# A change to a kernel

A Trainium2 kernel in Tile. Each change is traced through the code before it is run; then its result is given, and at the end why.

## The kernel

This version passes the check below. Parts that the changes do not touch are left out, as marked.

~~~python
from contextlib import ExitStack
import numpy as np
import concourse.bass as bass
import concourse.tile as tile
from concourse import mybir
from concourse._compat import with_exitstack
from concourse.masks import make_identity
F32 = mybir.dt.float32
I32 = mybir.dt.int32
AF = mybir.ActivationFunctionType
ALU = mybir.AluOpType
AX = mybir.AxisListType
PSUM = bass.MemoryType.PSUM
P = 128
D = 256
# ... lines 16 to 21 stand in the diff
    NB = a["x"].shape[0]
    NT = 2 * NB
    const = ctx.enter_context(tc.tile_pool(name="const", bufs=1))
    xp = ctx.enter_context(tc.tile_pool(name="xp", bufs=1))
    hp = ctx.enter_context(tc.tile_pool(name="hp", bufs=2))
    sp = ctx.enter_context(tc.tile_pool(name="sp", bufs=2))
    wp = ctx.enter_context(tc.tile_pool(name="wp", bufs=3))
    def weights(name):
        return wp.tile([P, 8192], F32, tag="w", name=name)
    def load_rows(w, at, name):
        c, e = a[name].shape[0] // P, a[name].shape[1]
        dst = w[:, at : at + c * e].rearrange("p (c e) -> p c e", c=c)
        nc.sync.dma_start(out=dst, in_=a[name].rearrange("(c p) e -> p c e", p=P))
        return dst
    def load_attention(which):
        w = weights(f"w_{which}")
        at = {n: load_rows(w, 2048 * i, f"{which}_{n}") for i, n in enumerate(("wv", "wq", "wk", "wo"))}
        return [at[n] for n in ("wq", "wk", "wv", "wo")]
    def load_const(name, shape, src, queue=nc.sync):
        t = const.tile(shape, F32, tag=name, name=name)
        queue.dma_start(out=t, in_=src)
        return t
    xs = []
# ... lines 45 to 56 left out
    dram = ctx.enter_context(tc.tile_pool(name="dram", bufs=1, space=bass.MemoryType.DRAM))
    def ctx_rows(b, pool, bufs=2):
# ... lines 59 to 63 left out
    ident = const.tile([P, P], F32, tag="ident", name="ident")
# ... lines 65 to 67 left out
    nc.gpsimd.affine_select(
        out=cneg, in_=cneg, compare_op=ALU.is_ge, fill=NEG, base=0,
        pattern=[[-1, P]], channel_multiplier=1,
    )
    tri3 = const.tile([P, 3, P], F32, tag="tri3", name="tri3")
    nc.gpsimd.memset(tri3, 1.0)
    for i in (0, 2):
        nc.gpsimd.affine_select(
            out=tri3[:, i, :], in_=tri3[:, i, :], compare_op=ALU.is_ge, fill=0.0, base=0,
            pattern=[[1, P]], channel_multiplier=-1,
# ... lines 78 to 115 left out
        on = "v" if eng is nc.vector else "g"
# ... lines 117 to 146 left out
    def transposed(h, psum, tag, **kw):
        ps = psum.tile([P, 2, S], F32, tag=tag, name="ps_hT", **kw)
        for c in range(2):
            for t in range(2):
                nc.tensor.transpose(
                    ps[:, c, t * P : (t + 1) * P], h[:, t, c * P : (c + 1) * P], ident
                )
        return ps
    def two_k(ps, lhsT, rhs):
        for c in range(2):
            nc.tensor.matmul(ps, lhsT=lhsT(c), rhs=rhs(c), start=(c == 0), stop=(c == 1))
    def out_proj(b, psum, zT, wo, n):
        po = psum.tile([P, 2, D], F32, tag="mm", name="po")
        for t in range(2):
            for c in range(n):
                nc.tensor.matmul(
                    po[:, t, :], lhsT=zT(c)[:, t * P : (t + 1) * P], rhs=wo(c),
                    start=(c == 0), stop=(c == n - 1),
                )
        nc.vector.tensor_tensor(xs[b], xs[b], po, ALU.add)
    def staggered(steps):
        live = []
        steps = iter(steps)
        while True:
# ... lines 171 to 182 stand in the diff
                rows = slice(64 * j, 64 * j + 64)
                nc.tensor.matmul(
                    sc[:, j, at : at + ks], lhsT=qk[rows, 0, qs], rhs=qk[rows, 1, 0:ks],
                    start=True, stop=True,
                )
        blocks = sc[:, :, 0:384].rearrange("p j (a k) -> p j a k", a=3)
        nc.vector.tensor_tensor(
# ... lines 190 to 197 stand in the diff
            for j in range(2):
                nc.scalar.activation(
                    pr[:, j, sl], sc[:, j, sl], AF.Exp, bias=nmx[:, qt, j : j + 1],
# ... lines 201 to 206 stand in the diff
                ALU.mult,
            )
        return pr
    def pair_T(psum, tag, bufs, pT, blocks, copy):
        tr = psum.tile([P, 512], F32, tag=tag, name="tr", bufs=bufs)
        for src, at in blocks:
            nc.tensor.transpose(tr[:, at : at + P], src, ident)
        copy(pT, tr[:, 0 : P * len(blocks)])
    def causal_pair_av(av, v, pT):
        for j in range(2):
            nc.tensor.matmul(
                av[64 * j : 64 * j + 64, :], lhsT=v(0, j), rhs=pT[:, j, 0:S],
                start=True, stop=False,
            )
        for j in range(2):
            nc.tensor.matmul(
                av[64 * j : 64 * j + 64, P:S], lhsT=v(1, j), rhs=pT[:, j, S:384],
# ... lines 224 to 227 left out
    def context4(b, pool, mm, wk, wv, kt, vt, cpool=None):
        ct = ctx_rows(b, cpool or pool, 3 if cpool else 2)
        yield
        ps = mm([P, 2, S], "ps_k4")
# ... lines 232 to 237 left out
        ps = mm([P, 2, D], "ps_v4")
# ... lines 239 to 244 left out
    def fill(gens, n, ahead=1):
        for _ in range(n):
            while gens and next(gens[0], 0) == 0:
                gens.pop(0)
                if len(gens) > ahead:
                    next(gens[ahead])
    rt_stack = ctx.enter_context(ExitStack())
    rt = rt_stack.enter_context(tc.tile_pool(name="rt", bufs=1, side="right"))
    NSLOT = 8 * NB * S
    gates = rt.tile([P, NT, 2], F32, tag="gates", name="gates")
    hots = rt.tile([P, NT, 2, 8], F32, tag="hots", name="hots")
    slots = rt.tile([P, NT, 2], F32, tag="slots", name="slots")
    rows = rt.tile([P, NT, 2], I32, tag="rows", name="rows")
    count = rt.tile([P, 8], F32, tag="count", name="count")
    first = rt.tile([P, 8], F32, tag="first", name="first")
    num = rt.tile([P, NT], F32, tag="num", name="num")
    ones = rt.tile([P, P], F32, tag="ones", name="ones")
    nc.gpsimd.memset(count, 0.0)
    for e in range(8):
        nc.gpsimd.memset(first[:, e : e + 1], float(e * NB * S - 1))
    nc.gpsimd.iota(rows, pattern=[[P, NT], [0, 2]], base=0, channel_multiplier=1)
    nc.vector.tensor_copy(num, rows[:, :, 0])
# ... lines 267 to 272 stand in the diff
        pool = st.enter_context(tc.tile_pool(name="s01", bufs=2))
        psum = st.enter_context(tc.tile_pool(name="p01", bufs=2, space=PSUM))
        nw = pool.tile([P, D], F32, tag="nw", name="nw", bufs=1)
        nc.sync.dma_start(out=nw, in_=a["m_nw"].partition_broadcast(P))
        gw = pool.tile([P, 2, 8], F32, tag="gw", name="gw", bufs=1)
        nc.sync.dma_start(out=gw, in_=a["m_gw"].rearrange("(c p) e -> p c e", p=P))
        b2 = pool.tile([8, D], F32, tag="b2", name="b2", bufs=1)
        nc.sync.dma_start(out=b2, in_=a["m_b2"])
        bo0 = pool.tile([P, D], F32, tag="bo0", name="bo0", bufs=1)
        nc.sync.dma_start(out=bo0, in_=a["a0_bo"].partition_broadcast(P))
        zero = pool.tile([P, NSLOT // P], F32, tag="zT", name="zero", bufs=8)
        nc.gpsimd.memset(zero, 0.0)
# ... lines 285 to 287 left out
        def mm_tile(shape, name):
            return psum.tile(shape, F32, tag="mm", name=name, bufs=4)
# ... lines 290 to 305 left out
            hTs[l, b] = hp.tile([P, 2, S], F32, tag="hT", name="hT")
# ... lines 307 to 316 left out
        def project(l, b, hp, i):
# ... lines 318 to 320 left out
                    mm_tile([P, 2, S], "ps_qk"),
                    pool.tile([P, 2, S], F32, tag="qk", name="qk", bufs=2),
                )
            ps, qk = qks[l, b, hp]
# ... lines 325 to 337 left out
        def scores(l, b, hp):
            _, qk = qks.pop((l, b, hp))
# ... lines 340 to 343 left out
            sc = psum.tile([P, 2, 2, S], F32, tag="sc", name="sc", bufs=2)
            for t in range(2):
                for j in range(2):
                    part = slice(64 * j, 64 * j + 64)
# ... lines 348 to 351 left out
            nmx = pool.tile([P, 2, 2], F32, tag="nmx", name="nmx", bufs=4)
            sm = pool.tile([P, 2, 2], F32, tag="sm", name="sm", bufs=4)
            pr = prs[l, b, hp] = pool.tile([P, 2, 2, S], F32, tag="pr", name="pr", bufs=4)
# ... lines 355 to 374 left out
                    pTs[l, b, hp] = pool.tile([P, 2, 384], F32, tag="pT", name="pT", bufs=2)
# ... lines 376 to 379 left out
                    pTs[l, b, hp] = pool.tile([P, 2, 2, S], F32, tag="pT", name="pT", bufs=2)
# ... lines 381 to 385 left out
            pair_T(psum, "mm", 4, pT, blocks, nc.scalar.copy if l and j else nc.vector.tensor_copy)
# ... lines 387 to 389 left out
            av = mm_tile([P, S], "av")
# ... lines 391 to 401 left out
            zT = zTs[l, b, hp] = pool.tile([P, S], F32, tag="zT", name="zT", bufs=8)
# ... lines 403 to 407 left out
            po = mm_tile([P, D], "po")
# ... lines 409 to 418 left out
        def route(b):
# ... lines 420 to 447 left out
            lgp = psum.tile([P, 2, 8], F32, tag="mm", name="lgp", bufs=4)
# ... lines 449 to 484 left out
            pp = psum.tile([P, 2, 2, 8], F32, tag="mm", name="pp", bufs=4)
# ... lines 486 to 490 left out
            at = pool.tile([P, 2, 8], F32, tag="at", name="at", bufs=1)
# ... lines 492 to 497 left out
            sl = pool.tile([P, 2, 2, 8], F32, tag="sl", name="sl", bufs=1)
# ... lines 499 to 504 left out
            for t in range(2):
                for k in range(2):
                    nc.gpsimd.indirect_dma_start(
                        out=perms[2 * t + k],
                        out_offset=bass.IndirectOffsetOnAxis(ap=si[:, t, k : k + 1], axis=0),
                        in_=num[:, 2 * b + t : 2 * b + t + 1], in_offset=None,
                    )
            cps = psum.tile([8, 2, P], F32, tag="mm", name="cps", bufs=4)
# ... lines 513 to 517 left out
            pb = psum.tile([P, 2, D], F32, tag="mm", name="pb", bufs=4)
# ... lines 519 to 532 left out
        def step(n):
            at = [duos[n - k] if 0 <= n - k < len(duos) else None for k in range(4)]
            new, sc, tr, av = at
# ... lines 536 to 565 left out
            for i, x in enumerate(rest):
                x()
                if i >= 1 and trs:
                    trs.pop(0)()
            for x in trs:
                x()
            for g in list(routing):
                if next(g, 0) == 0:
                    routing.remove(g)
            if n >= 4 and n - 4 < len(duos) and duos[n - 4][0] == 1 and duos[n - 4][2] == 3:
                routing.append(route(duos[n - 4][1]))
                next(routing[-1])
        with tc.manual_schedule(engines={mybir.EngineType.PE}):
            prepare(0, 0)
            rows_T(0, 0)
            values(0, 0, 0)
            n = 0
            early = []
            while n < len(duos) + 4 or routing:
                if n == 2:
# ... lines 586 to 591 stand in the diff
                    w4 = []
                    for name, cols in (("x1_wqk", slice(D, 2 * D)), ("x1_wv", slice(0, D))):
                        w = pool.tile([P, 2, D], F32, tag="v", name="w4", bufs=6)
                        nc.sync.dma_start(
                            out=w, in_=a[name][:, cols].rearrange("(c p) e -> p c e", p=P)
                        )
                        w4.append(w)
                    early = [
                        context4(b, pool, mm_tile, *w4, ("qk", 2), ("v", 6))
                        for b in range(EARLY)
                    ]
                    next(early[0])
                    next(early[1])
# ... lines 605 to 608 left out
    ve_stack = ctx.enter_context(ExitStack())
    vep = ve_stack.enter_context(tc.tile_pool(name="vep", bufs=1, side="right"))
# ... lines 611 to 617 left out
    with ExitStack() as st:
        pool = st.enter_context(tc.tile_pool(name="s2", bufs=2))
        psum = st.enter_context(tc.tile_pool(name="p2", bufs=2, space=PSUM))
        w34 = weights("w34")
# ... lines 622 to 631 left out
        def once(shape, name, dt=F32):
            return pool.tile(shape, dt, tag=name, name=name, bufs=1)
# ... lines 634 to 642 left out
        nc.gpsimd.iota(ti, pattern=[[1, NTILE]], base=0, channel_multiplier=0)
# ... lines 644 to 650 left out
        nc.gpsimd.iota(nthi, pattern=[[0, 1]], base=0, channel_multiplier=1)
        nc.vector.tensor_copy(nth, nthi)
        for hf in range(2):
            for q in range(4):
                part = slice(NT * q, NT * q + NT)
                nc.gpsimd.memset(own[part, hf, 4 * hf + q : 4 * hf + q + 1], 1.0)
                nc.gpsimd.memset(off[part, hf : hf + 1], 1024.0 * (4 * hf + q))
        for q in range(1, 4):
            part = slice(NT * q, NT * q + NT)
            nc.vector.tensor_scalar(nth[part, :], nth[part, :], float(-NT * q), None, ALU.add)
        nt = once([P, 8], "nt")
        lim = once([P, NT], "lim")
        big = once([P, 8, NT], "big")
# ... lines 664 to 730 left out
        def expert_tile(i):
            g = pool.tile([P, D], F32, tag="g", name="g", bufs=6)
            nc.gpsimd.indirect_dma_start(
                out=g, out_offset=None, in_=hd,
                in_offset=bass.IndirectOffsetOnAxis(ap=tok[:, i : i + 1], axis=0),
# ... lines 736 to 763 left out
            po = psum.tile([P, D], F32, tag="o", name="po", bufs=2)
            for f in range(4):
                nc.tensor.matmul(
                    po, lhsT=hg[:, f, :], rhs=w_moe[1][:, bass.ds(o + 256 * f, 256)],
# ... lines 768 to 772 left out
        with tc.manual_schedule(engines={mybir.EngineType.PE}):
# ... lines 774 to 776 left out
    def load_ffn(gate):
        w_ve, w_oe = weights("w_ve"), weights("w_oe")
        for w in (w_ve, w_oe):
            nc.gpsimd.tensor_copy(w[0:1, :].rearrange("p (n k) -> p n k", k=256)[:, :, 0], gate)
        for g in range(4):
            at = w_ve[:, 2048 * g : 2048 * (g + 1)].rearrange("p (k c f) -> p k c f", k=2, c=2)
            for k in range(2):
                nc.sync.dma_start(
                    out=at[:, k], in_=a["f_ve"][2 * g + k].rearrange("(c p) f -> p c f", p=P)
                )
            nc.sync.dma_start(
                out=w_oe[:, 2048 * g : 2048 * (g + 1)].rearrange("p (e d) -> p e d", e=8),
                in_=a["f_oe"][g].rearrange("e p d -> p e d"),
            )
        w_ffn.extend((w_ve, w_oe))
    SETS = [(b, m, o) for b in range(NB) for m in range(2) for o in range(2)]
    def normalised(tr, out_, m, o, pool, least):
        dn = pool.tile([P, 2, 4], F32, tag="dn", name="dn", bufs=2)
        if least is None:
            nc.vector.reciprocal(dn, tr[:, :, :, 16])
        else:
            nc.vector.tensor_scalar(dn, tr[:, :, :, 16], least, None, ALU.max)
            nc.vector.reciprocal(dn, dn)
        nc.vector.tensor_tensor(
# ... lines 801 to 807 stand in the diff
        nc.gpsimd.memset(w, 0.0)
        nms.append(w)
    with ExitStack() as st:
        pool = st.enter_context(tc.tile_pool(name="s3", bufs=2))
        psum = st.enter_context(tc.tile_pool(name="p3", bufs=4, space=PSUM))
# ... lines 813 to 816 left out
        def mm3(shape, name):
            return psum.tile(shape, F32, tag="mm", name=name, bufs=4)
        def gather3(b):
            for t in range(2):
                for r in range(2):
                    y = ys3[b, t, r] = pool.tile([P, D], F32, tag="y", name="y", bufs=4)
                    nc.gpsimd.indirect_dma_start(
                        out=y, out_offset=None, in_=yd,
                        in_offset=bass.IndirectOffsetOnAxis(
                            ap=rows[:, 2 * b + t, r : r + 1], axis=0
# ... lines 827 to 851 left out
            hTs[b] = hp.tile([P, 2, S], F32, tag="hT", name="hT")
# ... lines 853 to 863 left out
            ons[b] = pool.tile([P, 2, D], F32, tag="on", name="on", bufs=2)
        def project3(b, m):
# ... lines 866 to 870 left out
            qk = pool.tile([P, 2, S], F32, tag="qk", name="qk", bufs=2)
# ... lines 872 to 874 left out
        def features3(b, m):
            qk, ex = qks[b, m]
# ... lines 877 to 881 left out
        def scores3(b, m, o):
            qk, ks = qks[b, m]
            at = ats[b, m, o] = pool.tile([P, 12, P], F32, tag="at", name="at", bufs=3)
            scs = [psum.tile([P, 2, 512], F32, tag="sc", name="sc", bufs=2) for _ in range(2)]
# ... lines 886 to 938 left out
        def output3(b):
            po = pos3[b] = mm3([P, 2, D], "po")
# ... lines 941 to 954 left out
        def step3(s):
            def at_(k):
                return SETS[k] if 0 <= k < len(SETS) else None
# ... lines 958 to 983 left out
            if q == 3:
                if 0 <= b - 1 < NB:
                    out_T(b - 1)
                if b + 1 < NB:
                    values3(b + 1)
        with tc.manual_schedule(engines={mybir.EngineType.PE, mybir.EngineType.DVE}):
            for g in late[:3]:
                next(g)
# ... lines 992 to 996 left out
            fill(late, 8, 2)
            for s in range(-3, len(SETS) + 7):
                step3(s)
                fill(late, 3 if s < 0 else 1, 2)
                if s == 10:
# ... lines 1002 to 1008 stand in the diff
            for t in range(2):
# ... lines 1010 to 1018 stand in the diff
        gt = gp.tile([P, 16, 8], F32, tag="gt", name="gt")
        gtf = gt.rearrange("p a e -> p (a e)")
        nc.vector.tensor_scalar(gtf, ps.rearrange("p t e -> p (t e)"), -80.0, None, ALU.max)
        nc.scalar.activation(gtf, gtf, AF.Exp, scale=-1.0)
# ... lines 1023 to 1036 stand in the diff
        for t in range(2):
            nc.tensor.transpose(
                ps[:, t, :], gm[:, t, :, :].rearrange("p h e -> p (h e)"), ident
            )
        gmT = gp.tile([64, S], F32, tag="gmT", name="gmT")
        nc.scalar.copy(gmT, ps.rearrange("p t s -> p (t s)"))
        gd = gds5[b] = dram.tile([64, S], F32, tag="gd", name="gd", bufs=2)
        nc.sync.dma_start(out=gd, in_=gmT)
    with ExitStack() as st:
        pool = st.enter_context(tc.tile_pool(name="s4", bufs=2))
        psum = st.enter_context(tc.tile_pool(name="p4", bufs=2, space=PSUM))
        bv1 = pool.tile([P, D], F32, tag="bv1", name="bv1", bufs=1)
# ... lines 1049 to 1051 left out
        def mm4(shape, name):
            return psum.tile(shape, F32, tag="mm", name=name, bufs=2)
        def sc4():
            return [psum.tile([P, 2, 2, S], F32, tag="sc", name="sc", bufs=3) for _ in range(2)]
# ... lines 1056 to 1078 left out
            hTs[b] = hp.tile([P, 2, S], F32, tag="hT", name="hT")
# ... lines 1080 to 1091 left out
        def scores4(b, m, o):
            q, k, nm = qs[b, m], k4s[b][:, m], nms[2 * m + o]
            scs = sc4()
            for t in range(2):
                for j in range(4):
                    part = slice(32 * j, 32 * j + 32)
# ... lines 1098 to 1115 left out
        def exps4(b, m, o):
            q, k = qs[b, m], k4s[b][:, m]
            scs = sc4()
            for t in range(2):
                for j in range(4):
                    part = slice(32 * j, 32 * j + 32)
# ... lines 1122 to 1125 left out
            pT = pTs[b, m, o] = pool.tile([P, 4, 2, S], F32, tag="pT", name="pT", bufs=2)
            for i in range(2):
                nc.scalar.activation(pT[:, 2 * i : 2 * i + 2], scs[i], AF.Exp)
        def weighted4(b, m, o):
            pT = pTs.pop((b, m, o))
# ... lines 1131 to 1139 left out
        def finish4(b, m, o):
# ... lines 1141 to 1143 left out
            tr = mm4([P, 2, 4, 32], "tr_z")
# ... lines 1145 to 1155 left out
        def step4(s):
            def at_(k):
                return SETS[k] if 0 <= k < len(SETS) else None
            if at_(s):
                scores4(*SETS[s])
            if at_(s - 3):
                weighted4(*SETS[s - 3])
            if at_(s - 2):
                exps4(*SETS[s - 2])
            if at_(s - 1):
                maxima4(*SETS[s - 1])
            if s % 2 == 0 and at_(s + 2):
                project4(*SETS[s + 2][:2])
            if s % 4 == 1 and s // 4 + 1 < NB:
                rows4(s // 4 + 1)
            if s % 4 == 3 and s // 4 + 2 < NB:
                prepare4(s // 4 + 2)
            if s % 4 == 1 and s // 4 + 1 < NB:
                keys4(s // 4 + 1)
            if s % 4 == 3 and s // 4 + 1 < NB:
                values4(s // 4 + 1)
            if s % 4 == 0 and 0 <= s // 4 - 2 < NB:
                statistics5(s // 4 - 2)
            if at_(s - 4):
# ... lines 1180 to 1190 stand in the diff
        pool = st.enter_context(tc.tile_pool(name="s5", bufs=2))
        psum = st.enter_context(tc.tile_pool(name="p5", bufs=1, space=PSUM))
        w_ve, w_oe = w_ffn
        wve = [w_ve[:, 2048 * g : 2048 * (g + 1)] for g in range(4)]
# ... lines 1195 to 1215 stand in the diff
                    out=gr[64 * j : 64 * j + 64].rearrange("p e s -> p (e s)"),
                    in_=gds5[b][8 * h : 8 * h + 8, :]
                    .rearrange("e s -> (e s)")
                    .partition_broadcast(64),
# ... lines 1220 to 1250 stand in the diff
                    ut[:, es, :], gr[:, es, :], av.unsqueeze(1).to_broadcast([P, 4, S]), ALU.mult
                )
            yield 5
            if hp == 0:
                pos[b] = psum.tile([P, 2, 512], F32, tag="po", name="po", bufs=1)
            po = pos[b][:, :, 0:D]
            for t in range(2):
                for e in range(8):
                    nc.tensor.matmul(
                        po[:, t, :], lhsT=ut[:, e, t * P : (t + 1) * P], rhs=woe[hp][:, e, :],
                        start=(hp == 0 and e == 0), stop=(hp == 3 and e == 7),
                    )
# ... lines 1263 to 1277 stand in the diff
    nb = i["x"].shape[0]
    def heads_last(w):
        return c(w.transpose(1, 0, 2).reshape(D, -1))
    def columns(v):
        return c(v.reshape(-1, P).T)
    wqkv = i["L1_attn_w_qkv"]
    return {
        "x": c(i["x"]),
        "ctxT": c(i["ctx_1024"].reshape(nb * S, D).T),
# ... lines 1287 to 1290 left out
        "a0_wo": c(i["L0_attn_Wo"].reshape(1024, D)),
# ... lines 1292 to 1338 left out
~~~

## The check

Each version is built for the chip and then run in the instruction-level simulator with its race detector on. The run must end, and the outputs must be finite and agree with the reference within bounds. A version can fail by a data race, a semaphore race, a deadlock, NaN or inf, wrong values, a read of memory that it has not written, or a refusal by the build. The simulator fills memory that was never written with NaN and refuses most reads of bytes that still belong to an earlier tile. Tile gives a tile its slot at its first write; tiles of one tag take their slots in the order in which the code first writes them, while other ready work may be reordered; a deadlock over slots is found when the kernel is built. The race detector takes semaphore waits and drains, with what follows from them, as order. Queue order serves between TensorE's matmuls and transposes, except in the row-tile case below; on another engine it does not order a compute instruction's write after an earlier compute instruction's read, whatever the distance. It also counts as data races, when nothing orders them, two engines on one PSUM bank and 32-partition quadrant, reads included; two matmuls from different row tiles of one tiling mode into one bank and quadrant; and two Pool instructions in which different Q7 cores both read or both write the same 16 partitions, the cores being counted from each operand's start partition. A wait on an engine's compute instruction covers its earlier compute instructions. Most reads of SBUF or PSUM bytes last written under another tensor's name are refused, padding included.

## Change 1, to the kernel above

~~~diff
--- before.py
+++ after.py
@@ -16,6 +16,7 @@
 S = 256
 NEG = -3.0e38
 EARLY = 2
+NDENSE = 3
 @with_exitstack
 def decoder(ctx: ExitStack, tc: tile.TileContext, a: dict, out: bass.AP):
     nc = tc.nc
@@ -171,12 +172,15 @@
             new = next(steps, None)
             if new is None and not live:
                 return
-            live += [[k, g] for k, g in new or ()]
-            live.sort(key=lambda x: x[0])
-            for x in live:
-                x[0] = next(x[1], None)
-            live = [x for x in live if x[0] is not None]
-    def causal_pair(pool, psum, qk, bufs=2, keep=3):
+            advance(live, new or ())
+    def advance(live, new, between=lambda: None):
+        live += [[k, g] for k, g in new]
+        live.sort(key=lambda x: x[0])
+        for x in live:
+            x[0] = next(x[1], None)
+            between()
+        live[:] = [x for x in live if x[0] is not None]
+    def causal_pair(pool, psum, qk, bufs=2, keep=3, small=None):
         sc = psum.tile([P, 2, 512], F32, tag="sc", name="sc", bufs=bufs)
         for qs, ks, at in ((slice(0, P), P, 0), (slice(P, S), S, P)):
             for j in range(2):
@@ -190,8 +194,8 @@
             blocks[:, :, 0::2, :], blocks[:, :, 0::2, :],
             cneg.unsqueeze(1).unsqueeze(1).to_broadcast([P, 2, 2, P]), ALU.add,
         )
-        nmx = pool.tile([P, 2, 2], F32, tag="nmx", name="nmx", bufs=keep)
-        sm = pool.tile([P, 2, 2], F32, tag="sm", name="sm", bufs=keep)
+        nmx = pool.tile([P, 2, 2], F32, tag="nmx", name="nmx", bufs=small or keep)
+        sm = pool.tile([P, 2, 2], F32, tag="sm", name="sm", bufs=small or keep)
         pr = pool.tile([P, 2, 384], F32, tag="pr", name="pr", bufs=keep)
         for qt, sl in ((0, slice(0, P)), (1, slice(P, 384))):
             nc.vector.tensor_reduce(nmx[:, qt, :], sc[:, :, sl], AX.X, ALU.max, negate=True)
@@ -201,6 +205,8 @@
                     accum_out=sm[:, qt, j : j + 1],
                 )
         nc.vector.reciprocal(sm, sm)
+        if small:
+            return pr, sm
         for qt, sl, n in ((0, slice(0, P), P), (1, slice(P, 384), S)):
             nc.gpsimd.tensor_tensor(
                 pr[:, :, sl], pr[:, :, sl], sm[:, qt, :].unsqueeze(2).to_broadcast([P, 2, n]),
@@ -267,6 +273,11 @@
     nc.gpsimd.memset(ones, 1.0)
     hd = dram.tile([NB * S, D], F32, tag="hd", name="hd")
     perms = [dram.tile([NSLOT, 1], F32, tag=f"perm{i}", name=f"perm{i}") for i in range(4)]
+    NSB = NB - NDENSE
+    NTS = 2 * NSB + 8
+    zds = [dram.tile([NTS * P, 64], F32, tag=f"zd{h}", name=f"zd{h}") for h in range(8)]
+    yds = [dram.tile([NTS * P, D], F32, tag=f"yo{h}", name=f"yo{h}") for h in range(8)]
+    zhs = [dram.tile([P, 4 * 64], F32, tag=f"zh{b}", name=f"zh{b}") for b in range(NSB)]
     hTs, vts, zTs, prs, pTs, qks, hs, cts, mks = {}, {}, {}, {}, {}, {}, {}, {}, {}
     w_moe = []
     with ExitStack() as st:
@@ -586,6 +597,11 @@
                     wts[1] = load_attention("x0")
                     for p in perms:
                         nc.sync.dma_start(out=p.rearrange("(p f) o -> p (f o)", p=P), in_=zero)
+                    for z in zds:
+                        nc.sync.dma_start(
+                            out=z.rearrange("(p n f) k -> p n (f k)", p=P, f=2),
+                            in_=zero[:, 0:P].unsqueeze(1).to_broadcast([P, NTS // 2, P]),
+                        )
                 if n == 4 * NB + 4:
                     load_moe()
                 if n == len(duos) - 1:
@@ -801,7 +817,7 @@
             out_.rearrange("p t (m j o k) -> p m o t j k", m=2, j=4, o=2)[:, m, o],
             tr[:, :, :, 0:16], dn.unsqueeze(3).to_broadcast([P, 2, 4, 16]), ALU.mult,
         )
-    nmp = ctx.enter_context(tc.tile_pool(name="nmp", bufs=1))
+    nmp = ve_stack.enter_context(tc.tile_pool(name="nmp", bufs=1, side="right"))
     nms = []
     for i in range(4):
         w = nmp.tile([P, 2, P], F32, tag=f"nm{i}", name=f"nm{i}", bufs=1)
@@ -1002,7 +1018,7 @@
                     load_ffn(xs[2][0:1, 0, 0:32])
     gp = ctx.enter_context(tc.tile_pool(name="gp", bufs=2))
     hTs5, gms5, gds5 = {}, {}, {}
-    def before5(b, mm):
+    def rows5(b, mm):
         h = normed(5, b)
         ps = mm([P, 2, S], "ps_hT")
         for c in range(2):
@@ -1010,9 +1026,15 @@
                 nc.tensor.transpose(
                     ps[:, c, t * P : (t + 1) * P], h[:, t, c * P : (c + 1) * P], ident
                 )
-        hT = hTs5[b] = hp.tile([P, 2, S], F32, tag="hT", name="hT")
+        if b < 12:
+            at = 512 * b if b < 8 else 2048 + 512 * b
+            hT = w34[:, at : at + 512].rearrange("p (c s) -> p c s", c=2)
+        else:
+            hT = hp.tile([P, 2, S], F32, tag="hT", name="hT")
+        hTs5[b] = hT
         nc.scalar.copy(hT, ps)
-        yield 6
+    def gates5(b, mm, gm, best=None):
+        hT = hTs5[b]
         ps = mm([P, 2, 64], "ps_g")
         for t in range(2):
             two_k(ps[:, t, :], lambda c: hT[:, c, t * P : (t + 1) * P], lambda c: wg[:, c, :])
@@ -1023,14 +1045,21 @@
         nc.vector.tensor_scalar(gtf, gtf, 1.0, None, ALU.add)
         nc.vector.reciprocal(gtf, gtf)
         m = gp.tile([P, 16], F32, tag="m", name="m")
-        nc.vector.tensor_reduce(m, gt, AX.X, ALU.max)
+        if best is None:
+            best = m
+        nc.vector.tensor_reduce(best, gt, AX.X, ALU.max)
         oh = gp.tile([P, 16, 8], F32, tag="oh", name="oh")
-        nc.vector.tensor_tensor(oh, gt, m.unsqueeze(2).to_broadcast([P, 16, 8]), ALU.is_equal)
+        nc.vector.tensor_tensor(oh, gt, best.unsqueeze(2).to_broadcast([P, 16, 8]), ALU.is_equal)
         nc.vector.tensor_tensor(oh, oh, rev.unsqueeze(1).to_broadcast([P, 16, 8]), ALU.mult)
         nc.vector.tensor_reduce(m, oh, AX.X, ALU.max)
         nc.vector.tensor_tensor(oh, oh, m.unsqueeze(2).to_broadcast([P, 16, 8]), ALU.is_equal)
+        nc.vector.tensor_tensor(gm.rearrange("p t h e -> p (t h) e"), oh, gt, ALU.mult)
+        return oh
+    def before5(b, mm):
+        rows5(b, mm)
+        yield 6
         gm = gms5[b] = gp.tile([P, 2, 8, 8], F32, tag="gm", name="gm")
-        nc.vector.tensor_tensor(gm.rearrange("p t h e -> p (t h) e"), oh, gt, ALU.mult)
+        gates5(b, mm, gm)
         yield 6
         yield 6
         ps = mm([64, 2, P], "ps_gT")
@@ -1180,11 +1209,10 @@
                 finish4(*SETS[s - 4])
         with tc.manual_schedule(engines={mybir.EngineType.PE}):
             prepare4(0)
-            first5 = before5(0, mm4)
             for s in range(-3, len(SETS) + 5):
                 step4(s)
-                if s >= len(SETS) - 1:
-                    next(first5, None)
+                if s in (len(SETS) + 1, len(SETS) + 3):
+                    rows5((s - len(SETS)) // 2, mm4)
     ve_stack.close()
     rt_stack.close()
     with ExitStack() as st:
@@ -1195,21 +1223,293 @@
         wve = [w.rearrange("p (k c f) -> p k c f", k=2, c=2) for w in wve]
         woe = [w_oe[:, 2048 * g : 2048 * (g + 1)].rearrange("p (e d) -> p e d", e=8) for g in range(4)]
         pos = {}
+        def once(shape, name, dt=F32):
+            return pool.tile(shape, dt, tag=name, name=name, bufs=1)
+        gms = once([P, NSB, 2, 8, 8], "gms")
+        for b in range(NSB):
+            gms5[b] = gms[:, b]
+        gval = once([P, 2 * NSB, 8], "gval")
+        rank = once([P, 2 * NSB, 8], "rank")
+        slots5 = once([P, 2 * NSB, 8], "slots5", I32)
+        count5 = once([P, 64], "count5")
+        nt5 = once([P, 64], "nt5")
+        tb5 = once([P, 8, 8], "tb5")
+        base5 = once([P, 8, 8], "base5")
+        tf5 = once([P, NTS], "tf5")
+        ti5 = once([P, NTS], "ti5", I32)
+        eoff5 = once([1, 8, NTS], "eoff5", I32)
+        nc.gpsimd.memset(count5, 0.0)
+        nc.gpsimd.memset(tb5, 0.0)
+        nc.gpsimd.iota(ti5, pattern=[[1, NTS]], base=0, channel_multiplier=0)
+        nc.vector.tensor_copy(tf5, ti5)
+        zu = once([P, 2048], "zu")
+        uts = [zu, w34[:, 6144:8192]]
+        grs = [w34[:, 0:2048], w34[:, 2048:4096]]
+        uts, grs = ([x.rearrange("p (e s) -> p e s", e=8) for x in y] for y in (uts, grs))
         def mm5(shape, name):
-            return psum.tile(shape, F32, tag="mm", name=name, bufs=3)
-        def pair5(b, hp):
-            hT, gm = hTs5[b], gms5[b]
+            return psum.tile(shape, F32, tag="mm", name=name, bufs=4)
+        def queries_keys(b, hp):
+            hT = hTs5[b]
             cols = slice(hp * P, (hp + 1) * P)
-            ps = psum.tile([P, 2, S], F32, tag="mm", name="ps_qk", bufs=3)
+            ps = mm5([P, 2, S], "ps_qk")
             for i in range(2):
                 two_k(ps[:, i, :], lambda c: wfqk[i][:, c, cols], lambda c: hT[:, c, :])
             qk = pool.tile([P, 2, S], F32, tag="qk", name="qk", bufs=2)
             nc.scalar.mul(qk[:, 0, :], ps[:, 0, :], 0.125)
             nc.scalar.copy(qk[:, 1, :], ps[:, 1, :])
+            return qk
+        def gated_values(b, hp, vv, t):
+            tv = pool.tile([P, 2, 8, 64], F32, tag="tv", name="tv", bufs=1)
+            for j in range(2):
+                ps = mm5([P, 8, 64], "ps_ve")
+                two_k(
+                    ps.rearrange("p e k -> p (e k)"),
+                    lambda c: hTs5[b][:, c, t * P : (t + 1) * P],
+                    lambda c: wve[hp][:, j, c, :],
+                )
+                nc.vector.tensor_tensor(
+                    tv[:, j], ps,
+                    gms5[b][:, t, 2 * hp + j, :].unsqueeze(2).to_broadcast([P, 8, 64]), ALU.mult,
+                )
+            nc.vector.tensor_tensor(tv[:, :, 0:4, :], tv[:, :, 0:4, :], tv[:, :, 4:8, :], ALU.add)
+            nc.vector.tensor_tensor(tv[:, :, 0:2, :], tv[:, :, 0:2, :], tv[:, :, 2:4, :], ALU.add)
+            nc.vector.tensor_tensor(vv[:, t], tv[:, :, 0, :], tv[:, :, 1, :], ALU.add)
+        def head_T(pr, pT, j):
+            pair_T(
+                psum, "mm", 4, pT[:, j], [(pr[:, j, i * P : (i + 1) * P], i * P) for i in range(3)],
+                nc.scalar.copy,
+            )
+        PAIRS = [(b, q) for q in range(4) for b in range(NSB)]
+        NS = len(PAIRS)
+        qks5, prs5, pTs5, vvs5, ohs5 = {}, {}, {}, {}, {}
+        def ranks5(b):
+            oh = ohs5.pop(b)
+            pp = mm5([P, 2, 2, 64], "pp5")
+            for i, w in enumerate((tri3[:, 0, :], ones5)):
+                nc.tensor.matmul(
+                    pp[:, i].rearrange("p t e -> p (t e)"), lhsT=w,
+                    rhs=oh.rearrange("p a e -> p (a e)"), start=True, stop=True,
+                )
+            at = gp.tile([P, 2, 64], F32, tag="gt", name="at5")
+            for t in range(2):
+                nc.vector.tensor_tensor(at[:, t, :], pp[:, 0, t, :], count5, ALU.add)
+                nc.vector.tensor_tensor(count5, pp[:, 1, t, :], count5, ALU.add)
+            at = at.rearrange("p t (h e) -> p (t h) e", e=8)
+            nc.vector.tensor_tensor(at, at, oh, ALU.mult)
+            nc.vector.tensor_reduce(
+                rank[:, 2 * b : 2 * b + 2, :].rearrange("p t h -> p (t h)"), at, AX.X, ALU.add
+            )
+        def plan5():
+            lim = ti5.bitcast(F32)[:, 0 : 2 * NSB]
+            nc.vector.tensor_scalar(lim, tf5[:, 0 : 2 * NSB], float(P), None, ALU.mult)
+            for i in range(2):
+                n = 32 * 2 * NSB
+                big = pool.tile([P, 1024], F32, tag="tv", name="big", bufs=1)[:, 0:n]
+                big = big.rearrange("p (a i) -> p a i", a=32)
+                part = slice(32 * i, 32 * i + 32)
+                nc.vector.tensor_tensor(
+                    big, count5[:, part].unsqueeze(2).to_broadcast([P, 32, 2 * NSB]),
+                    lim.unsqueeze(1).to_broadcast([P, 32, 2 * NSB]), ALU.is_gt,
+                )
+                nc.vector.tensor_reduce(nt5[:, part], big, AX.X, ALU.add)
+            ntv = nt5.rearrange("p (h e) -> p h e", e=8)
+            for e in range(7):
+                nc.vector.tensor_tensor(tb5[:, :, e + 1], tb5[:, :, e], ntv[:, :, e], ALU.add)
+            nc.vector.tensor_scalar(base5, tb5, float(P), -1.0, ALU.mult, ALU.add)
+            yield
+            for b0 in range(0, NSB, 7):
+                n = min(7, NSB - b0)
+                big = pool.tile([P, 1024], F32, tag="tv", name="big", bufs=1)[:, 0 : 128 * n]
+                big = big.rearrange("p (a h e) -> p a h e", h=8, e=8)
+                nc.vector.scalar_tensor_tensor(
+                    big, gms[:, b0 : b0 + n].rearrange("p b t h e -> p (b t) h e"), 0.0,
+                    base5.unsqueeze(1).to_broadcast([P, 2 * n, 8, 8]), ALU.is_gt, ALU.mult,
+                )
+                tt = slice(2 * b0, 2 * b0 + 2 * n)
+                sb = pool.tile([P, 1024], F32, tag="tv", name="sb", bufs=1)[:, 0 : 16 * n]
+                sb = sb.rearrange("p (a h) -> p a h", h=8)
+                nc.vector.tensor_reduce(sb, big, AX.X, ALU.add)
+                nc.vector.tensor_tensor(slots5[:, tt, :], sb, rank[:, tt, :], ALU.add)
+                yield
+            for hp in range(4):
+                big = pool.tile([P, 1024], F32, tag="tv", name="big", bufs=1)
+                big = big[0:1, 0 : 16 * NTS].rearrange("p (h i e) -> p h i e", h=2, e=8)
+                nc.vector.tensor_tensor(
+                    big, tf5[0:1, :].unsqueeze(1).unsqueeze(3).to_broadcast([1, 2, NTS, 8]),
+                    tb5[0:1, 2 * hp : 2 * hp + 2, :].unsqueeze(2).to_broadcast([1, 2, NTS, 8]),
+                    ALU.is_ge,
+                )
+                ef = pool.tile([P, 2 * NTS], F32, tag="ef", name="ef", bufs=1)
+                ef = ef[0:1, :].rearrange("p (h i) -> p h i", h=2)
+                nc.vector.tensor_reduce(ef, big, AX.X, ALU.add)
+                nc.vector.tensor_scalar(
+                    eoff5[:, 2 * hp : 2 * hp + 2, :], ef, -1.0, float(D), ALU.add, ALU.mult
+                )
+                yield
+        def scores5(b, hp):
+            prs5[b, hp] = causal_pair(pool, psum, qks5.pop((b, hp)), bufs=1, keep=2, small=4)
+        def heads5(b, hp, j):
+            if j == 0:
+                pTs5[b, hp] = pool.tile([P, 2, 384], F32, tag="pT", name="pT", bufs=2)
+            head_T(prs5[b, hp][0], pTs5[b, hp], j)
+        def values5(b, hp, t):
+            if t == 0:
+                vvs5[b, hp] = pool.tile([P, 2, 2, 64], F32, tag="vv", name="vv", bufs=2)
+            gated_values(b, hp, vvs5[b, hp], t)
+        zr_at, zrs = [0], {}
+        def zr_slot():
+            k = 256 * (zr_at[0] % 8)
+            zr_at[0] += 1
+            return zu[:, k : k + 256].rearrange("p (t j k) -> p t j k", t=2, j=2)
+        def outputs5(b, hp):
+            pT, vv, (_, sm) = pTs5.pop((b, hp)), vvs5.pop((b, hp)), prs5.pop((b, hp))
+            ps = mm5([P, 2, 2, 64], "ps_z")
+            for j in range(2):
+                nc.tensor.matmul(
+                    ps[:, 0, j, :], lhsT=pT[:, j, 0:P], rhs=vv[:, 0, j, :], start=True, stop=True
+                )
+                for k in range(2):
+                    nc.tensor.matmul(
+                        ps[:, 1, j, :], lhsT=pT[:, j, (k + 1) * P : (k + 2) * P],
+                        rhs=vv[:, k, j, :], start=(k == 0), stop=(k == 1),
+                    )
+            zsc = pool.tile([P, 2, 2], F32, tag="zsc", name="zsc", bufs=2)
+            nc.vector.tensor_tensor(
+                zsc, sm, gval[:, 2 * b : 2 * b + 2, 2 * hp : 2 * hp + 2], ALU.mult
+            )
+            zr = zrs[b, hp] = zr_slot()
+            nc.vector.tensor_tensor(
+                zr, ps, zsc.unsqueeze(3).to_broadcast([P, 2, 2, 64]), ALU.mult
+            )
+            if hp == 0:
+                nc.sync.dma_start(out=zhs[b], in_=zrs.pop((b, hp)).rearrange("p t j k -> p (t j k)"))
+        def back5(b):
+            zr = zrs[b, 0] = zr_slot()
+            nc.sync.dma_start(out=zr.rearrange("p t j k -> p (t j k)"), in_=zhs[b])
+        def scatter5(b, hp, t, last):
+            zr = zrs.pop((b, hp)) if last else zrs[b, hp]
+            for j in range(2):
+                h = 2 * hp + j
+                nc.gpsimd.indirect_dma_start(
+                    out=zds[h],
+                    out_offset=bass.IndirectOffsetOnAxis(
+                        ap=slots5[:, 2 * b + t, h : h + 1], axis=0
+                    ),
+                    in_=zr[:, t, j, :], in_offset=None,
+                )
+        def gather5(b, hp, t):
+            for j in range(2):
+                h = 2 * hp + j
+                g = pool.tile([P, D], F32, tag="g5", name="g5", bufs=4)
+                nc.gpsimd.indirect_dma_start(
+                    out=g, out_offset=None, in_=yds[h],
+                    in_offset=bass.IndirectOffsetOnAxis(ap=slots5[:, 2 * b + t, h : h + 1], axis=0),
+                )
+                nc.vector.tensor_tensor(xs[b][:, t, :], xs[b][:, t, :], g, ALU.add)
+            if hp == 3 and t == 1:
+                nc.sync.dma_start(out=out[b].rearrange("(t p) d -> p t d", p=P), in_=xs[b])
+        UNITS = [(q, j, g) for q in range(4) for g in range(NTS // 2) for j in range(2)]
+        z2s = []
+        for k in range(6):
+            z2 = once([P, 2, P], f"z2_{k}")
+            nc.gpsimd.memset(z2, 0.0)
+            z2s.append(z2)
+        zT2s = {}
+        done5 = {"loaded": 0, "transposed": 0, "out": 0}
+        def load2(u):
+            q, j, g = UNITS[u]
+            nc.sync.dma_start(
+                out=z2s[u % 6][:, :, 64 * j : 64 * j + 64],
+                in_=zds[2 * q + j][2 * P * g : 2 * P * (g + 1), :]
+                .rearrange("(i p) k -> p i k", p=P),
+            )
+        def transposed2(u):
+            ps = mm5([P, 2, P], "ps_z2")
+            for i in range(2):
+                nc.tensor.transpose(ps[:, i, :], z2s[u % 6][:, i, :], ident)
+            zT = zT2s[u] = pool.tile([P, 2, P], F32, tag="zT2", name="zT2", bufs=3)
+            nc.scalar.copy(zT, ps)
+        def expert_at(u):
+            q, j, g = UNITS[u]
+            return [
+                nc.tensor.value_load(
+                    eoff5[0:1, 2 * q + j, 2 * g + i : 2 * g + i + 1], min_val=0, max_val=7 * D
+                )
+                for i in range(2)
+            ]
+        def expert5(u, at):
+            q, j, g = UNITS[u]
+            zT = zT2s.pop(u)
+            po = mm5([P, 2, D], "po_t")
+            for i in range(2):
+                nc.tensor.matmul(
+                    po[:, i, :], lhsT=zT[:, i, :],
+                    rhs=w_oe[:, bass.ds(at[i] + 2048 * q, D)], start=True, stop=True,
+                )
+            y = pool.tile([P, 2, D], F32, tag="y5", name="y5", bufs=3)
+            nc.scalar.copy(y, po)
+            nc.sync.dma_start(
+                out=yds[2 * q + j][2 * P * g : 2 * P * (g + 1), :]
+                .rearrange("(i p) d -> p i d", p=P),
+                in_=y,
+            )
+        def loads5(s):
+            d = done5
+            while d["loaded"] < min(len(UNITS), d["transposed"] + 6):
+                if ready[UNITS[d["loaded"]][0]] > s:
+                    return
+                load2(d["loaded"])
+                d["loaded"] += 1
+        def unit5(s):
+            d = done5
+            u = d["out"]
+            if u >= min(quota[s], d["loaded"]):
+                return
+            while d["transposed"] <= u:
+                transposed2(d["transposed"])
+                d["transposed"] += 1
+            at = expert_at(u)
+            while d["transposed"] < min(u + 3, d["loaded"]):
+                transposed2(d["transposed"])
+                d["transposed"] += 1
+            expert5(u, at)
+            d["out"] += 1
+            loads5(s)
+        def step5(s, more):
+            def at_(k):
+                return PAIRS[k] if 0 <= k < NS else None
+            unit5(s)
+            if at_(s - 1):
+                scores5(*at_(s - 1))
+            unit5(s)
+            if at_(s):
+                qks5[at_(s)] = queries_keys(*at_(s))
+            unit5(s)
+            if at_(s - 2):
+                heads5(*at_(s - 2), 0)
+                values5(*at_(s - 2), 0)
+                unit5(s)
+                heads5(*at_(s - 2), 1)
+            if at_(s - 3):
+                outputs5(*at_(s - 3))
+            for x in more:
+                x()
+            unit5(s)
+            if at_(s - 2):
+                values5(*at_(s - 2), 1)
+                unit5(s)
+        def pair5(b, hp):
+            gm = gms5[b]
+            n = 4 * b + hp
+            qk = queries_keys(b, hp)
             yield 1
-            pr = causal_pair(pool, psum, qk, bufs=1)
+            pr = causal_pair(pool, psum, qk, bufs=1, keep=2, small=4)
+            pr, sm = pr
+            for qt, sl, w in ((0, slice(0, P), P), (1, slice(P, 384), S)):
+                for j in range(2):
+                    nc.scalar.mul(pr[:, j, sl], pr[:, j, sl], sm[:, qt, j : j + 1])
             yield 9
-            gr = pool.tile([P, 8, S], F32, tag="gr", name="gr", bufs=2)
+            gr = grs[n % 2]
             for j in range(2):
                 h = 2 * hp + j
                 nc.sync.dma_start(
@@ -1220,31 +1520,14 @@
                 )
             vv = pool.tile([P, 2, 2, 64], F32, tag="vv", name="vv", bufs=2)
             for t in range(2):
-                tv = pool.tile([P, 2, 8, 64], F32, tag="tv", name="tv", bufs=1)
-                for j in range(2):
-                    ps = psum.tile([P, 8, 64], F32, tag="mm", name="ps_ve", bufs=3)
-                    two_k(
-                        ps.rearrange("p e k -> p (e k)"),
-                        lambda c: hT[:, c, t * P : (t + 1) * P],
-                        lambda c: wve[hp][:, j, c, :],
-                    )
-                    nc.vector.tensor_tensor(
-                        tv[:, j], ps,
-                        gm[:, t, 2 * hp + j, :].unsqueeze(2).to_broadcast([P, 8, 64]), ALU.mult,
-                    )
-                nc.vector.tensor_tensor(tv[:, :, 0:4, :], tv[:, :, 0:4, :], tv[:, :, 4:8, :], ALU.add)
-                nc.vector.tensor_tensor(tv[:, :, 0:2, :], tv[:, :, 0:2, :], tv[:, :, 2:4, :], ALU.add)
-                nc.vector.tensor_tensor(vv[:, t], tv[:, :, 0, :], tv[:, :, 1, :], ALU.add)
+                gated_values(b, hp, vv, t)
             pT = pool.tile([P, 2, 384], F32, tag="pT", name="pT", bufs=2)
             for j in range(2):
-                pair_T(
-                    psum, "tr", 1, pT[:, j], [(pr[:, j, i * P : (i + 1) * P], i * P) for i in range(3)],
-                    nc.scalar.copy,
-                )
+                head_T(pr, pT, j)
                 yield 2 if j == 0 else 0
-            av = psum.tile([P, S], F32, tag="mm", name="av", bufs=3)
+            av = mm5([P, S], "av")
             causal_pair_av(av, lambda t, j: vv[:, t, j, :], pT)
-            ut = pool.tile([P, 8, S], F32, tag="ut", name="ut", bufs=2)
+            ut = uts[(n + 1) % 2]
             for g in range(2):
                 es = slice(4 * g, 4 * g + 4)
                 nc.vector.tensor_tensor(
@@ -1263,15 +1546,75 @@
             if hp == 3:
                 nc.vector.tensor_tensor(xs[b], xs[b], po, ALU.add)
                 nc.sync.dma_start(out=out[b].rearrange("(t p) d -> p t d", p=P), in_=xs[b])
-        def steps5():
-            for b in range(NB):
-                for hp in range(4):
-                    new = [(3, pair5(b, hp))]
-                    if hp == 2 and b + 1 < NB:
-                        new.append((6, before5(b + 1, mm5)))
-                    yield new
-        with tc.manual_schedule(engines={mybir.EngineType.PE}):
-            staggered(steps5())
+        DENSE = [(b, q) for b in range(NSB, NB) for q in range(4)]
+        END = NS + len(DENSE)
+        ready, quota, n = {}, [], 0
+        first = {0: 31, 1: 37, 2: 44, 3: 57}
+        for q in range(4):
+            ready[q] = first[q] - 1
+        for s in range(END + 20):
+            n = max([n] + [34 * q for q in range(4) if s >= first[q]])
+            q = max([q for q in range(4) if s >= first[q]], default=None)
+            if q is not None:
+                n = min(n + (9 if q == 3 else 6), 34 * (q + 1))
+            quota.append(n)
+        scat = {}
+        for b in range(NSB):
+            scat.setdefault(17 + b, []).append((b, 0))
+        for k in range(NSB, NS):
+            scat.setdefault(k + 4, []).append(PAIRS[k])
+        gath = {}
+        for q, first_step, per in ((0, 38, 2), (1, 51, 4), (2, 57, 6), (3, 62, 9)):
+            for i in range(2 * NSB):
+                gath.setdefault(first_step + i // per, []).append((i // 2, q, i % 2))
+        ones5 = once([P, P], "ones5")
+        nc.gpsimd.memset(ones5, 1.0)
+        live = []
+        plan = plan5()
+        def new_before(b):
+            return (6, before5(b, mm5))
+        with tc.manual_schedule(engines={mybir.EngineType.PE, mybir.EngineType.Pool}):
+            s = 0
+            while s < END or live or s <= max(gath):
+                more = []
+                if s < NSB:
+                    def gates(b=s):
+                        ohs5[b] = gates5(b, mm5, gms5[b], gval[:, 2 * b : 2 * b + 2, :]
+                                         .rearrange("p t h -> p (t h)"))
+                    more.append(gates)
+                if 0 <= s - 1 < NSB:
+                    more.append(lambda: ranks5(s - 1))
+                if s + 2 < NSB and s >= 0:
+                    more.append(lambda: rows5(s + 2, mm5))
+                for b, q in scat.get(s + 1, ()):
+                    if q == 0:
+                        back5(b)
+                sc, ga = list(scat.get(s, ())), list(gath.get(s, ()))
+                for t in range(2):
+                    for b, q in sc:
+                        scatter5(b, q, t, t == 1)
+                    for x in ga[t * len(ga) // 2 : (t + 1) * len(ga) // 2]:
+                        gather5(*x)
+                loads5(s)
+                if s < NS + 3:
+                    step5(s, more)
+                if s >= NSB:
+                    next(plan, None)
+                if s == NS - 4:
+                    advance(live, [new_before(NSB)])
+                elif live or NS <= s < END:
+                    new = []
+                    if NS <= s < END:
+                        b, q = DENSE[s - NS]
+                        new.append((3, pair5(b, q)))
+                        if q == 2 and b + 1 < NB:
+                            new.append(new_before(b + 1))
+                    def between():
+                        if s >= NS:
+                            unit5(s)
+                            unit5(s)
+                    advance(live, new, between)
+                s += 1
 def _layout(i):
     c = np.ascontiguousarray
     i = {k: np.asarray(v) for k, v in i.items()}
~~~

### Trace

1. Hunks in order.
- `NDENSE = 3` added.
- `staggered` split into `advance`; `causal_pair` gains `small`.
- `nmx`, `sm` get `bufs=small or keep`.
- `causal_pair` returns `pr, sm` unnormalised when `small` is set.
- DRAM tiles `zds`, `yds` (8 each, `NTS*P` rows) and `zhs` (NSB) added.
- At `n == 2`, each `zds` is filled from `zero[:, 0:P]`.
- `nmp` moves to `ve_stack`, right side.
- `before5` split into `rows5` (hT becomes a view of `w34` for b < 12) and `gates5`.
- `gates5` takes `best` and returns `oh`.
- Stage 4 tail calls `rows5(0)`, `rows5(1)`.
- Stage 5: new `once` tiles, `uts`/`grs` as views of `zu` and `w34`, tag `mm` at 4 bufs, routing, scatter to `zds`, expert matmuls to `yds`, gathers into `xs`.
- `pair5` uses `gated_values`, `head_T`, `grs`, `uts`.
- New driver loop, with PE and Pool under manual schedule.

2. Sizes. NB is not printed. `34 * q` units per q, with `2 * (NTS // 2)` units per q, gives NTS = 34, NSB = 13, NB = 16; this agrees with `NT * q` spanning 128 partitions. NS = 52, END = 64, 136 units. Worst case per head is 26 tiles plus at most 7 of padding, 33 ≤ 34. `zero` has 32768/128 = 256 columns; the fill is [128, 17, 128] on both sides, 4352×64 elements.

3. PSUM banks in `p5`: `mm` 4×1 (largest tile 2 KiB), `sc` 1×2, `po` 1×2, `tr` gone. The total is 8 of 8. Row tiles j = 0, 1 of `sc` stay in separate banks. `ps_z` groups are written one after another, each closed before the next `start=True`, which clears bits and keeps data. `pp5` halves are 128 columns each, single matmuls.

4. Is `w34` overlapped? hT sits at 512b for b < 8 (0..4096) and at 6144..8192 for b = 8..11; 4096..6144 is untouched. The loads into `w34` (lines 622 to 631) are left out, so which stage-4 weights lay there is not visible. All accesses carry the name `w34`, so Tile orders by trace order. `rows5(0)` comes at s = len+1 and `rows5(1)` at len+3, after the last projections at s ≤ len−2. The last read of an hT in `w34` is `values5` of (11, 3) at s = 52. `grs` (0..4096) is first written after `yield 9` of `pair5(13, 0)`: started at s = 52, `causal_pair` at 53, `gr` at 54. In that step `step5(54)` reads no hT. `uts[1]` comes later still. Tag `w` holds `w34`, `w_ve`, `w_oe`: three tiles in 3 slots.

5. Tag `hT`, 2 slots. hT12 is written at s = 10 and last read at 53. hT13 is written at 48, and hT14 at s = 54 (`q == 2`), after hT12's last read. No cycle forms.

6. Ring `zu`, 8 slots. `outputs5(k)` runs at s = k+3; `back5(b)` at s = 16+b, ahead of that step's output. Allocations 0..12 occur at s = 3..15 and go to `zhs` at once. At s = 16, back(0) takes allocation 13 and out(13) takes 14; both are scattered at s = 17. At s = 28, back(12) and out(25) are scattered at 29. Each lives one step with two allocations per step, far short of 8. The last scatter is at s = 55, before `advance`. `ut = uts[(n+1)%2]` is `w34` for n = 52, and `zu` first for n = 53, written at s ≥ 56.

7. Plan timing. `ranks5(12)` runs at s = 13 inside `step5`; the first `next(plan)` follows in the same step. `slots5` rows 0..13 are written at s = 14, rows 14..25 at 15, `eoff5` at 16..19. The first scatter is at 17 and the first `value_load` at 31. `big` and `sb` share one `tv` slot and are both operands of `tensor_reduce(sb, big, ...)`. Does `sb` need a slot while `big` is live? Both come from `pool.tile([P, 1024], F32, tag="tv", ..., bufs=1)`. `big` is released only after its last reader, which is this reduce. `sb` gets its slot at its first write, which is this same reduce. The instruction needs the single slot twice.

8. Testing step 7 for an exit. In the first loop the reduce writes `nt5`, and in the third it writes `ef` (tag `ef`); both are different tags. In the middle loop `sb` carries `tag="tv"` with `bufs=1`, only the name differs, and tags share slots. No copy stands between `scalar_tensor_tensor(big, ...)` and `tensor_reduce(sb, big, AX.X, ALU.add)`. The slices `[:, 0:896]` and `[:, 0:112]` do not split the slot, since allocation is per tile. The pool default of 2 is overridden at every `tv` call, `gated_values` included. The loop is traced at s = 14 with b0 = 0, n = 7, on every schedule. The reduce waits for the release of `big`, and that release waits for the reduce.

9. Remaining places. q = 0 scatters end at s = 29, loads start at 30; q = 1 ends at 29, q = 2 at 42 against ready 43, q = 3 at 55 against 56. Quotas reach 34 at s = 36, 68 at 42, 102 at 49. `step5` offers six `unit5` calls while `at_(s-2)` holds, so gathers at 38 and 51 follow. For q = 3, `step5` has stopped and `between` gives two units per live generator, four or five of them; 34 units over s = 57..61 precede the gathers at 62. `z2s[u % 6]` keeps the parity of j, and the other half stays at the memset zero. `oh` (2 slots) lives one step. `at5` shares `gt` with 2 slots. The softmax and gate scale commute with the output matmul. In `s5`, `gr` and `ut` free 32 KiB, against roughly 35 KiB added.

10. Weighing. The `big`/`sb` cycle on tag `tv` is certain on every schedule and is found when the kernel is built. An SBUF shortage is possible but not shown, and a race among Pool's indirect DMAs could appear only in a run. The forecast is a deadlock over the `tv` slot at `tensor_reduce(sb, big, AX.X, ALU.add)`.

Verdict before the run: it deadlocks (chance of passing: 7 in 100).

### Result

The version deadlocked.

~~~text
DeadlockException: Deadlock detected!
Tile h_37438 (needed by I-37439, InstTensorScalarPtr from kernel.py::143) is waiting for a slot of tag 'h' (without tag= or offset=, a tile's tag is its name) of pool 'hp' (bufs=2); all of that tag's slots are held by h_35488, h_36294.
Tile sb_29352 (needed by I-29353, InstTensorReduce from kernel.py::1331) is waiting for a slot of tag 'tv' of pool 's5' (bufs=1); all of that tag's slots are held by big_29350.
Tile ps_qk_29448 (needed by I-29449, InstMatmult from kernel.py::158) is waiting for a slot of tag 'mm' of pool 'p5' (bufs=4); all of that tag's slots are held by ps_ve_29387, ps_ve_29391, ps_ve_29415, ps_ve_29419.
Tile zsc_29687 (needed by I-29688, InstTensorTensor from kernel.py::1377) is waiting for a slot of tag 'zsc' (without tag= or offset=, a tile's tag is its name) of pool 's5' (bufs=2); all of that tag's slots are held by zsc_29487, zsc_29587.
If the tiles on a line above must be live at the same time, raise bufs= for their tag or give some of them another tag.
  line 1678, in kernel: with tile.TileContext(nc) as tc:
~~~

## Trying a fix

Step 7 of the trace found this fault: the `tv` line names `sb_29352`, needed by `I-29353`, against `big_29350` in the single slot of pool `s5`. The `ps_qk`, `zsc` and `h` lines are likely work queued behind it. Columns 896 to 1007 of `big` can hold `sb`.

~~~diff
--- before.py
+++ after.py
@@ -1320,5 +1320,6 @@
             for b0 in range(0, NSB, 7):
                 n = min(7, NSB - b0)
-                big = pool.tile([P, 1024], F32, tag="tv", name="big", bufs=1)[:, 0 : 128 * n]
+                both = pool.tile([P, 1024], F32, tag="tv", name="big", bufs=1)
+                big = both[:, 0 : 128 * n]
                 big = big.rearrange("p (a h e) -> p a h e", h=8, e=8)
                 nc.vector.scalar_tensor_tensor(
@@ -1327,5 +1328,5 @@
                 )
                 tt = slice(2 * b0, 2 * b0 + 2 * n)
-                sb = pool.tile([P, 1024], F32, tag="tv", name="sb", bufs=1)[:, 0 : 16 * n]
+                sb = both[:, 896 : 896 + 16 * n]
                 sb = sb.rearrange("p (a h) -> p a h", h=8)
                 nc.vector.tensor_reduce(sb, big, AX.X, ALU.add)
~~~

The reduce now reads columns below 896 and writes columns 896 to at most 1007 of one tile, so it asks for no second slot, and the next `tv` tile waits only for the addition into `slots5`. No SBUF is added. The remaining risk is a second fault in the scatters, gathers or Pool order of stage 5, which never ran; the other printed tags count out, so passing is somewhat likelier than not. Chance of passing: 66 in 100.

The patched version passed the check.

The run confirms that the overlap of `big` and `sb` on one slot was the blocking fault, and that no second fault shows in the check; the patched version was not run on a chip. The patch cures the fault for the check. It gives up no part of the change and adds no SBUF. Reduce and addition still follow each other in data order, and the next `tv` tile still waits for the tile's last reader, now that addition.

## Why change 1 failed

The rule comes from the check and the message: tiles of one tag share `bufs` slots, and a tile takes its slot at its first write, so an instruction that reads one tile and first writes another of the same tag needs two.

The earlier passing kernel also had `tv` at `bufs=1`. There its tiles were filled from PSUM, worked on in place, or read into `vv`, another tag.

On a chip. The build stops while the instructions are being ordered, so no program exists and nothing reaches a chip.

The trace in hindsight. The forecast was right. Steps 7 and 8 decided it, with the true cause.

Step 9 has one false count and one loose one. "four or five of them": `pair5` takes six `next` calls and `before5` four, so seven generators are live at s = 57..61. The quota of 9 per step binds and reaches 136 at s = 60. "roughly 35 KiB added" is loose: the new `s5` tiles sum to 40,000 bytes per partition before padding, about 39 KiB, and `pr` going from three buffers to two gives 3 KiB back, so about 36 KiB net.

The patched version's pass settles the SBUF doubt for the build and the Pool-race doubt for the simulator only. Step 2 inferred NB = 16; step 4 rested on the left-out loads into `w34`.

To carry over. When a new scratch tile borrows an existing tag to save SBUF, count the tiles of that tag that must be live at once, each from its first write to its last use, and compare with `bufs`; the tiles that one instruction reads or writes are all live at it. An input and an output that are different tiles of a one-slot tag deadlock the build, whatever their names or slices.
